# A change to a kernel

A Trainium2 kernel in Tile for eight cores. Each change is traced through the code before it is run; then its result is given, and at the end why.

## The inputs

From the reference program:

~~~python
kernel_name = 'mk_conv_seq_d2_conv_nhwc512_r4_9a4b52'
~~~

The reference program's inputs, by name, type and shape, before any split over the cores:

~~~text
x: bfloat16 [8, 56, 56, 128]
L0_conv_mlp_h1_w: bfloat16 [896, 448]
L0_conv_mlp_w1_w: bfloat16 [896, 448]
L0_conv_mlp_c_w: bfloat16 [128, 128]
L0_conv_reweight_h_w: bfloat16 [128, 128]
L0_conv_reweight_w_w: bfloat16 [128, 128]
L0_conv_param_h: bfloat16 [1, 448]
L0_conv_param_w: bfloat16 [1, 448]
L1_conv_wq: bfloat16 [128, 128]
L1_conv_bq: bfloat16 [128]
L1_conv_wk: bfloat16 [128, 128]
L1_conv_bk: bfloat16 [128]
L1_conv_wv: bfloat16 [128, 128]
L1_conv_bv: bfloat16 [128]
L1_conv_wo: bfloat16 [128, 128]
L1_conv_bo: bfloat16 [128]
L1_conv_ln_gamma: bfloat16 [128]
L1_conv_ln_beta: bfloat16 [128]
L1_conv_spatial_bias: bfloat16 [59, 59]
~~~

## The kernel

This version passes the check below. Parts that the changes do not touch are left out, as marked.

~~~python
import numpy as np
import ml_dtypes
import concourse.bass as bass
import concourse.tile as tile
from concourse import mybir
from contextlib import ExitStack
BF = mybir.dt.bfloat16
F16 = mybir.dt.float16
F32 = mybir.dt.float32
ACTF = mybir.ActivationFunctionType
ALU = mybir.AluOpType
PSUM = bass.MemoryType.PSUM
ENG = mybir.EngineType
H = 56
W = 56
C = 128
NG = 8
# ... lines 18 to 23 stand in the diff
def _constants():
    t = np.arange(448)
    ke = np.arange(226, 449, 2)
    ko = np.arange(225, 449, 2)
    cst = np.zeros((512, 4, 128), np.float64)
    for grp, ks in ((0, ke), (2, ko)):
        ang = 2 * np.pi * ((np.outer(t, ks)) % 896) / 896.0
        cst[:448, grp, :NF] = np.cos(ang)
        cst[:448, grp + 1, :NF] = -np.sin(ang)
    cst = cst.reshape(4, 128, 4, 128).transpose(1, 0, 2, 3)
    n = np.arange(448)
    dst = np.zeros((NF, 4, 480), np.float64)
    for grp, ks in ((0, ke), (2, ko)):
        ang = 2 * np.pi * ((np.outer(ks, 2 * n)) % 896) / 896.0
        wgt = np.where(ks == 448, 0.5, 1.0)[:, None]
        dst[:, grp, :448] = -wgt * np.cos(ang)
        dst[:, grp + 1, :448] = wgt * np.sin(ang)
    sel = np.zeros((128, 2, 56), np.float64)
    for hh in range(2):
        for w in range(56):
            sel[hh * 64 + w, hh, w] = 1.0
    b16 = ml_dtypes.bfloat16
    fold = np.concatenate([sel[:, 0] + sel[:, 1], sel[:, 0] - sel[:, 1]], axis=1)
    ident = np.concatenate([sel[:, 0], sel[:, 1]], axis=1)
    eye = np.eye(128)
    s4 = np.zeros((128, 4))
    for i in range(4):
        s4[32 * i + 16, i] = 1.0
# ... lines 52 to 54 left out
    ssel = np.tile(np.eye(16), (8, 1))
    small = np.concatenate([fold, ident, eye, s4, hsel, ssel], axis=1)
# ... lines 57 to 62 left out
def kernel(tc, ins, outs):
    nc = tc.nc
    with ExitStack() as st:
        _body(tc, nc, ins, outs[0], st)
def _body(tc, nc, ins, out, st):
    cst_np, dst_np, small_np = _constants()
    cst_d = nc.inline_tensor(cst_np, name="dft_fwd")
    dst_d = nc.inline_tensor(dst_np, name="dft_inv")
    small_d = nc.inline_tensor(small_np, name="sel_small")
    x = ins["x"]
    xt = x.tensor if isinstance(x, bass.AP) else x
    x_off = x.offset if isinstance(x, bass.AP) else 0
    def xap(off, dims):
        return bass.AP(xt, x_off + off, dims)
    keep = st.enter_context(tc.tile_pool(name="keep", bufs=1))
    RS = W * C
    small = keep.tile([128, 404], BF, name="small")
    fold = small[:, 0:112]
    ident = small[:, 112:224]
    eye = small[:, 224:352]
    s4 = small[:, 352:356]
    hsel = small[:, 356:388]
    ssel = small[:, 388:404]
    qT = [keep.tile([128, TOK], BF, name=f"qT{g}") for g in range(2)]
    kT = [keep.tile([128, TOK], BF, name=f"kT{g}") for g in range(2)]
    vA = keep.tile([128, 24, 8, 32], BF, name="vA")
    vH = keep.tile([128, 2, 8, 32], BF, name="vH")
    x1T = keep.tile([128, TOK], BF, name="x1T")
    x1k = keep.tile([128, TOK], BF, name="x1k")
    EA = keep.tile([128, 104, 88], BF, name="EA")
# ... lines 93 to 102 stand in the diff
    lim = keep.tile([1, 2], F32, name="lim")
    nmax = keep.tile([128, 8], F32, name="nmax")
    flag = keep.tile([128, 1], mybir.dt.int32, name="flag")
# ... lines 106 to 112 stand in the diff
    l0w = pro.enter_context(tc.tile_pool(name="l0w", bufs=2))
    psm = pro.enter_context(tc.tile_pool(name="psm", bufs=1, space=PSUM))
    ps = pro.enter_context(tc.tile_pool(name="psp", bufs=6, space=PSUM))
    def bank(dt=F32, shape=(128, 512)):
        return ps.tile(list(shape), dt, name="bank", tag="bank")
    X = [l0.tile([128, 28, C], BF, name=f"X{b}") for b in range(2)]
    par = l0.tile([1, 2, 448], BF, name="par")
    cst = l0.tile([128, 4, 4, 128], F16, name="cst")
    dst = l0.tile([NF, 4, 480], F16, name="dst")
    mlpf = [l0.tile([128, 28 * C], BF, name=f"mlp{b}", tag=f"mt{b}") for b in range(2)]
    mlp = [m[:, 0 : 7 * 448].rearrange("p (a n) -> p a n", a=7) for m in mlpf]
    wsm = l0.tile([128, 3, 128], BF, name="wsm")
    brow = l0.tile([1, 2, 128], BF, name="brow")
    mlp_names = ("L0_conv_mlp_h1_w", "L0_conv_mlp_w1_w")
    def mlp_load(eng, b):
        eng.dma_start(out=mlp[b], in_=ins[mlp_names[b]][:, :].rearrange("(a p) i -> p a i", p=128))
    sb = ins["L1_conv_spatial_bias"]
    warm = l0.tile([128, 256], BF, name="warm")
    nc.vector.memset(warm[:], 0.0)
    nc.vector.memset(ones[:], 1.0)
    nc.vector.memset(zrow[:], 0.0)
    nc.vector.memset(epst[:], 1e-5)
    nc.scalar.activation(lim[:, 0:1], ones[0:1, 0:1], ACTF.Exp)
    nc.gpsimd.dma_start(
        out=frow[:, 0:59], in_=sb[:, 0:1].rearrange("a b -> b a"), allow_slow_non_contiguous=True
    )
    nc.sync.dma_start(out=small[:], in_=small_d[:, :])
    nc.scalar.dma_start(out=X[1][56:64], in_=xap(0, [[RS, 8], [C, 28], [1, C]]))
    nc.sync.dma_start(out=X[1][120:128], in_=xap(0, [[RS, 8], [C, 28], [1, C]]))
    nc.scalar.dma_start(out=X[1][0:56], in_=xap(0, [[RS, 56], [C, 28], [1, C]]))
    nc.scalar.dma_start(out=par[:, 1, :], in_=ins["L0_conv_param_w"][:, :])
    nc.sync.dma_start(out=X[1][64:120], in_=xap(28 * C, [[RS, 56], [C, 28], [1, C]]))
    nc.gpsimd.dma_start(out=X[0][120:128], in_=xap(0, [[C, 8], [RS, 28], [1, C]]))
    nc.scalar.dma_start(out=X[0][64:120], in_=xap(28 * RS, [[C, 56], [RS, 28], [1, C]]))
    nc.scalar.dma_start(out=cst[:].rearrange("p a b c -> p (a b c)"), in_=cst_d[:, :])
    nc.sync.dma_start(out=X[0][0:64], in_=xap(0, [[C, 64], [RS, 28], [1, C]]))
    nc.scalar.dma_start(out=par[:, 0, :], in_=ins["L0_conv_param_h"][:, :])
    mlp_load(nc.scalar, 1)
    nc.scalar.dma_start(out=dst[:].rearrange("p a b -> p (a b)"), in_=dst_d[:, :])
    mlp_load(nc.scalar, 0)
    def build_tables(row, tag, pool):
        fe_d = nc.dram_tensor(f"fe_{tag}", [128], BF)
        f2_d = nc.dram_tensor(f"f2_{tag}", [127, 112], BF)
        nc.sync.dma_start(out=fe_d[:].unsqueeze(0), in_=row[:])
        f2 = pool.tile([64, 112], BF, name="f2")
        nc.sync.dma_start(out=f2[:, 55:112], in_=bass.AP(fe_d, 0, [[1, 64], [1, 57]]))
        nc.vector.tensor_copy(f2[:, 0:55], f2[:, 110:55:-1])
        nc.sync.dma_start(out=bass.AP(f2_d, 63 * 112, [[112, 64], [1, 112]]), in_=f2[:])
        nc.sync.dma_start(
            out=bass.AP(f2_d, 62 * 112, [[56, 2], [-112, 63], [1, 56]]),
            in_=bass.AP(f2_d, 64 * 112, [[56, 2], [112, 63], [1, 56]]),
        )
        def f2ap(x0, y0, dims):
            return bass.AP(f2_d, (63 + x0) * 112 + 55 + y0, dims)
        for a in range(8):
            nc.sync.dma_start(
                out=EA[16 * a : 16 * a + 16], in_=f2ap(-48 - a, -47, [[1, 16], [112, 104], [1, 88]])
            )
        for a in range(16):
            nc.sync.dma_start(
# ... lines 173 to 179 stand in the diff
    for i, nm in enumerate(("L0_conv_reweight_h_w", "L0_conv_reweight_w_w", "L0_conv_mlp_c_w")):
        nc.gpsimd.dma_start(out=wsm[:, i, :], in_=ins[nm][:, :])
    for i, nm in enumerate(("L1_conv_wq", "L1_conv_wk", "L1_conv_wv")):
        nc.gpsimd.dma_start(out=wqkv[:, i, :], in_=ins[nm][:, :])
# ... lines 184 to 191 stand in the diff
    for g in range(2):
        for i in range(4):
            r0 = 64 * g + 16 * i
            nc.gpsimd.dma_start(
                out=woP[32 * i : 32 * i + 16, g, :], in_=ins["L1_conv_wo"][r0 : r0 + 16, :]
            )
    nc.gpsimd.memset(vA[:], 0.0)
    nc.gpsimd.memset(vH[:], 0.0)
    nc.gpsimd.memset(vA[:, :, :, 16:17], 1.0)
    nc.gpsimd.memset(vH[0:64, 0, :, 16:17], 1.0)
    nc.gpsimd.memset(vH[64:128, 1, :, 16:17], 1.0)
    flip = [0]
    def evac(o, i):
        flip[0] ^= 1
        if flip[0]:
            nc.vector.tensor_copy(o, i)
        else:
            nc.scalar.copy(o, i)
    Xf = [l0.tile([128, 8 * 448 + 64], BF, name=f"Xg{b}") for b in range(2)]
    Xg = [f[:, 0 : 8 * 448].rearrange("p (g t) -> p g t", g=8) for f in Xf]
    for b in range(2):
        nc.vector.memset(Xf[b][:, 8 * 448 :], 0.0)
    def regroup(b):
        for q in range(2):
# ... lines 216 to 227 left out
    hsb = [(kT[1], qT[1])[b][:112, 0:1792].rearrange("p (f n) -> p f n", f=4) for b in range(2)]
    abT = l0c.tile([128, 2, 56], F32, name="abT")
    xT = l0c.tile([128, TOK], BF, name="xT")
# ... lines 231 to 239 left out
    def fold_in(b):
        for gh in range(2):
            for kt in range(4):
                rows_ = 128 if kt < 3 else 64
                p = bank()
# ... lines 245 to 256 left out
    def exp_tables():
        fe = l0.tile([1, 128], BF, name="fe")
        nc.vector.tensor_copy(frow[:, 59:128], frow[:, 58:59].to_broadcast([1, 69]))
        nc.scalar.activation(fe[:], frow[:], ACTF.Exp)
        nc.vector.tensor_reduce(lim[:, 0:1], frow[:], axis=mybir.AxisListType.X, op=ALU.max, apply_absolute_value=True)
        nc.vector.tensor_scalar(lim[:, 0:1], lim[:, 0:1], -3.9, 3.9 * 75.0, op0=ALU.mult, op1=ALU.add)
        nc.vector.tensor_scalar_max(lim[:, 0:1], lim[:, 0:1], 0.0)
        nc.vector.tensor_tensor(lim[:, 1:2], lim[:, 0:1], lim[:, 0:1], op=ALU.mult)
        build_tables(fe, "exp", l0)
    def thresholds(b):
        p = bank()
        row = par[:, b, :].rearrange("p (h g) -> p g h", g=8) if b else par[:, b, :]
        nc.tensor.matmul(p[:112, :448], lhsT=ones[:, 0:112], rhs=row, start=True, stop=True)
        nc.scalar.activation(thr[:, b, :], p[:112, :448], ACTF.Relu)
        nc.scalar.activation(thr[:, b, :], thr[:, b, :], ACTF.Square)
    def small_weights():
        for i in range(2):
            p = bank(BF, (128, 128))
            nc.tensor.transpose(p[:], wsm[:, i, :], eye)
            evac(wT[:, i, :], p[:])
        p = bank()
        nc.tensor.matmul(p[:, :128], lhsT=wsm[:, 2, :], rhs=eye, start=True, stop=False)
        nc.tensor.matmul(p[:, :128], lhsT=eye, rhs=eye, start=False, stop=True)
# ... lines 280 to 282 left out
        for i in range(2):
            nc.gpsimd.tensor_copy(
                wqk[:, i, :, :, 0:16], wqkv[:, i, :].rearrange("p (g i d) -> p g i d", g=2, i=4)
# ... lines 286 to 289 left out
        p = bank()
        for i in range(2):
            for g in range(2):
                nc.tensor.matmul(
                    p[:, 2 * i + g : 2 * i + g + 1],
                    lhsT=brp[:, i, g].rearrange("p i d -> p (i d)"),
                    rhs=ones[:, 0:1],
# ... lines 297 to 304 left out
        nc.vector.tensor_copy(bcol[:], p[:, 0:2])
        nc.vector.tensor_copy(bvc[:, :, 16:17], p[:, 2:4].unsqueeze(2))
        p = bank()
        for g in range(2):
            nc.tensor.matmul(p[0:32, 0:128], lhsT=bvc[:, g, :], rhs=woP[:, g, :], start=g == 0, stop=False)
        nc.tensor.matmul(p[0:32, 0:128], lhsT=e16[:], rhs=borow[:], start=False, stop=True)
        nc.vector.tensor_tensor(woP[0:32, 0, :], woP[0:32, 0, :], p[0:32, 0:128], op=ALU.add)
    def mlp_transpose(b):
        for nt, (n0, nn) in enumerate(NT):
            p = bank(BF, (128, 896))
            for ob in range(7):
                nc.tensor.transpose(
                    p[:, ob * 128 : ob * 128 + 128], mlpf[b][:, 448 * ob + n0 : 448 * ob + n0 + 128], eye
                )
            evac(mlpT[b][:nn, nt, :], p[:nn, :])
    def x_transpose():
        for j in range(7):
            p = bank()
# ... lines 323 to 327 left out
    def spectrum(b):
        hs = hsb[b]
        for par_i in range(2):
            pr = bank()
            pi = bank()
            for ri, pp in enumerate((pr, pi)):
# ... lines 334 to 343 left out
            nc.scalar.activation(s0[:], pr[:112, :448], ACTF.Square)
            nc.scalar.activation(s1[:], pi[:112, :448], ACTF.Square)
            nc.vector.tensor_add(s0[:], s0[:], s1[:])
            nc.vector.tensor_tensor(s1[:], s0[:], thr[:, b, :], op=ALU.is_lt)
            for ri, pp in enumerate((pr, pi)):
                nc.vector.scalar_tensor_tensor(
                    hs[:, 2 * par_i + ri, :], pp[:112, :448], 1.0 / 448.0, s1[:], op0=ALU.mult, op1=ALU.mult
                )
    def inverse(b):
        for nt, (n0, nn) in enumerate(NT):
            p = bank()
            for grp in range(4):
                nc.tensor.matmul(
                    p[:, :448],
                    lhsT=dst[:, grp, n0 : n0 + 128],
                    rhs=hsb[b][:, grp, :],
                    start=grp == 0,
# ... lines 361 to 373 left out
    def mix(b):
        tokf = (l0, l0c)[b == 0].tile([128, 28 * C], BF, name=f"tok{b}", tag=f"mt{b}")
        tok[b] = tokf[:].rearrange("p (j c) -> p j c", j=28)
        for g in range(8):
            p = bank()
            for nt, (n0, nn) in enumerate(NT):
# ... lines 380 to 389 left out
    def warmup(n, rhs):
        for _ in range(n):
            nc.tensor.matmul(pmean[0][:, : rhs.shape[1]], lhsT=warm[:, 0:128], rhs=rhs, start=True, stop=True)
    def mean_x(b):
        for j in range(28):
            nc.tensor.matmul(
                pmean[b][:, :56], lhsT=X[b][:, j, :], rhs=fold[:, 0:56], start=j == 0, stop=False,
                skip_group_check=True,
            )
    def mean_tok(b):
        for j in range(28):
            nc.tensor.matmul(
                pmean[b][:, :56], lhsT=tok[b][:, j, :], rhs=fold[:, 0:56], start=False, stop=j == 27,
                skip_group_check=True,
            )
    def mean_weights(b):
        mz = kT[0][:, 0:960].rearrange("p (t n) -> p t n", t=4)
        nc.gpsimd.memset(mz, 0.0)
        for nt, (n0, nn) in enumerate(NT):
            p = bank()
# ... lines 410 to 413 left out
            nc.scalar.copy(mz[:nn, nt, 112:128], p[:nn, 0:16])
        return mz
    def mean_rec(b, mz):
        for g in range(8):
            for nt, (n0, nn) in enumerate(NT):
                nc.tensor.matmul(
# ... lines 420 to 424 left out
                    skip_group_check=True,
                )
    def mean_close(b):
        mT = l0w.tile([128, 56], BF, name="mT", tag="mT")
        nc.vector.tensor_scalar(mT[:], pmean[b][:, :56], 1.0 / 56.0, None, op0=ALU.mult)
        pa = bank()
        nc.tensor.matmul(pa[:, :56], lhsT=wT[:, b, :], rhs=mT[:], start=True, stop=True)
        nc.scalar.copy(abT[:, b, :], pa[:, :56])
    def pre_sum(b, j, view, pb=bank):
        p = pb()
# ... lines 435 to 465 left out
    tA = l0c.tile([128, TOK], BF, name="tA", tag="u0")
    tB = l0c.tile([128, TOK], BF, name="tB", tag="u1")
    for j in range(7):
        src = pre_sum(1, j, wview)
        sc = abT[:, 0, :].rearrange("p (ww j i) -> p j i ww", ww=2, j=7)[:, j].unsqueeze(3).to_broadcast([128, 4, 2, 56])
        nc.vector.tensor_tensor(wview(tB[:], j), src, sc, op=ALU.mult)
    mix(0)
    def combine(j, src=None):
        if src is None:
            src = pre_sum(0, j, hview)
        sc = abT[:, 1, :].rearrange("p (hh j i) -> p j i hh", hh=2, j=7)[:, j].unsqueeze(3).to_broadcast([128, 4, 2, 56])
        nc.vector.tensor_tensor(hview(tA[:], j), src, sc, op=ALU.mult)
    def finish_x1(j, add, copy, edge):
        sl = slice(j * QC, j * QC + QC)
        add.tensor_tensor(x1T[:, sl], tA[:, sl], tB[:, sl], op=ALU.add)
        xv = x1T[:, sl].rearrange("p (a w) -> p a w", a=8)
        copy(
            x1k[:, 384 * j : 384 * j + 384].rearrange("p (t a b) -> p a t b", t=3, a=8),
            xv[:, :, 0:48].rearrange("p a (t b) -> p a t b", t=3)[:, :, :, ::-1],
        )
        edge(x1k[:, 2688 + 64 * j : 2752 + 64 * j].rearrange("p (a b) -> p a b", a=8), xv[:, :, 48:56][:, :, ::-1])
    def make_k(pb, j, g, copy=nc.vector.tensor_copy):
        n0, n1 = 384 * j, 384 * j + 384 if j < 7 else TOK
        p = pb()
        nc.tensor.matmul(
            p[:, : n1 - n0],
            lhsT=wqk[:, 1, g].rearrange("p i d -> p (i d)"),
            rhs=x1k[:, n0:n1],
            start=True,
# ... lines 495 to 510 stand in the diff
            kt = 3 * j + i
            nc.tensor.matmul(
                p[:, i * 128 : i * 128 + 128],
                lhsT=x1k[:, 128 * kt : 128 * kt + 128],
                rhs=wqkv[:, 2, :],
                start=True,
                stop=True,
            )
        copy(vA[:, 3 * j : 3 * j + 3, :, 0:16], p[:, :384].rearrange("p (t h d) -> p t h d", t=3, h=8))
    def make_vh(pb):
        p = pb()
        for i in range(2):
            nc.tensor.matmul(
                p[64 * i : 64 * i + 64, 0:128], lhsT=x1k[:, 3072:3136], rhs=wqkv[:, 2, :], start=True, stop=True
            )
        for i in range(2):
            nc.vector.tensor_copy(
                vH[64 * i : 64 * i + 64, i, :, 0:16],
                p[64 * i : 64 * i + 64, 0:128].rearrange("p (h d) -> p h d", h=8),
            )
    vcopy, acopy, pcopy = nc.vector.tensor_copy, nc.scalar.copy, nc.gpsimd.tensor_copy
    pre = [pre_sum(0, j, hview) for j in range(6)]
# ... lines 533 to 539 stand in the diff
    finish_x1(1, nc.vector, pcopy, pcopy)
    combine(4, pre[4])
    combine(5, pre[5])
    combine(6)
    finish_x1(2, nc.vector, pcopy, pcopy)
    for j in range(3, 7):
        finish_x1(j, nc.gpsimd if j > 3 else nc.vector, pcopy, pcopy)
    pro.close()
    att = ExitStack()
    wk = att.enter_context(tc.tile_pool(name="wk", bufs=4, reuse_waits="tile"))
    wk1 = att.enter_context(tc.tile_pool(name="wk1", bufs=2, reuse_waits="tile"))
    pS = att.enter_context(tc.tile_pool(name="pS", bufs=2, space=PSUM, reuse_waits="tile"))
# ... lines 552 to 575 stand in the diff
        if kt < 21:
            hb, wc_ = kt // 3, kt % 3
# ... lines 578 to 583 stand in the diff
    def score(n):
# ... lines 585 to 591 stand in the diff
                for x_, kt in enumerate(kts):
                    nc.tensor.matmul(
                        sp[:, u, nq * x_ : nq * x_ + nq],
                        lhsT=kT[g][32 * i : 32 * i + 32, 128 * kt : 128 * kt + 128],
                        rhs=qT[g][32 * i : 32 * i + 32, q0 : q0 + nq],
                        start=True,
# ... lines 598 to 621 stand in the diff
            while v < nu and grp[v][:3] == grp[u][:3]:
# ... lines 623 to 642 stand in the diff
        pm_of[n] = pm
    def po_tile(b, g):
# ... lines 645 to 666 stand in the diff
                        lhsT=vA[:, kt, 4 * g + i, :],
                        rhs=pm[:, u, nq * x_ : nq * x_ + nq],
                        start=g == 0 and kt == 0,
# ... lines 670 to 690 stand in the diff
            inc = cc.remote_dma_broadcast_einops(every[:], stage, remote_sem=recv, repeat="R p f -> S p R f")
            cc.wait_inc(recv, inc, acquire=[every[:]])
        nc.sync.dma_start(
# ... lines 694 to 802 stand in the diff
    def norms(j, pb):
        sl = slice(j * QC, j * QC + QC)
        tiles = (qT[0], qT[1], kT[0], kT[1])
        sq = wk1.tile([128, 4, QC], BF, name="sq", tag="sq", bufs=1)
        for t, src in enumerate(tiles):
            nc.vector.tensor_tensor(sq[:, t, :], src[:, sl], src[:, sl], op=ALU.mult)
            yield 1
        yield 2
        p = pb()
        for t in range(4):
            nc.tensor.matmul(p[32 * t : 32 * t + 32, :QC], lhsT=hsel, rhs=sq[:, t, :], start=True, stop=True)
        nc.vector.tensor_reduce(nmax[:, j : j + 1], p[:, :QC], axis=mybir.AxisListType.X, op=ALU.max)
        yield 1
    def raise_flag():
        nm = wk1.tile([128, 1], BF, name="nm", bufs=1)
        nc.vector.tensor_reduce(nm[:], nmax[:, 0:7], axis=mybir.AxisListType.X, op=ALU.max)
        yield 1
        p = spare(0)()
        nc.tensor.matmul(p[0:1, 0:128], lhsT=nm[:], rhs=eye, start=True, stop=True)
        row = wk1.tile([1, 128], F32, name="row", bufs=1)
        nc.vector.tensor_copy(row[:], p[0:1, 0:128])
        yield 2
        top = wk1.tile([1, 2], F32, name="top", bufs=1)
        fl1 = wk1.tile([1, 8], BF, name="fl1", bufs=1)
        nc.vector.tensor_tensor(row[:, 0:64], row[:, 0:64], row[:, 64:128], op=ALU.mult)
        nc.vector.tensor_reduce(top[:, 0:1], row[:, 0:64], axis=mybir.AxisListType.X, op=ALU.max)
        nc.vector.tensor_tensor(top[:, 1:2], top[:, 0:1], lim[:, 1:2], op=ALU.is_lt)
        nc.vector.tensor_scalar(
            fl1[:], top[:, 1:2].to_broadcast([1, 8]), -1.0, 1.0, op0=ALU.mult, op1=ALU.add
        )
        yield 2
        p = spare(0)()
        nc.tensor.matmul(p[:, 0:8], lhsT=ones[:, 0:128], rhs=fl1[:], start=True, stop=True)
        fl = wk1.tile([128, 8], BF, name="fl", bufs=1)
        nc.vector.tensor_copy(fl[:], p[:, 0:8])
        yield 2
        fla = wk1.tile([128, 8, 8], BF, name="fla", bufs=1)
        with tc.collective(replica_groups=[list(range(8))], shared_outs=[fla[:]], sems=1) as cc:
            (recv,) = cc.sems
            inc = cc.remote_dma_broadcast_einops(fla[:], fl[:], remote_sem=recv, repeat="R p f -> S p R f")
            cc.wait_inc(recv, inc, acquire=[fla[:]])
        fl2 = wk1.tile([128, 8], F32, name="fl2", bufs=1)
        nc.gpsimd.tensor_copy(fl2[:], fla[:, :, 0])
        for w in (4, 2, 1):
            nc.gpsimd.tensor_tensor(fl2[:, 0:w], fl2[:, 0:w], fl2[:, w : 2 * w], op=ALU.add)
        nc.gpsimd.tensor_copy(flag[:], fl2[:, 0:1])
# ... lines 849 to 875 stand in the diff
            yield from norms(b + 1, spare(0))
            if b + 1 == HB:
                yield from raise_flag()
        return run
    def start_finish(b, g):
        q0, nq = blocks[b]
        jobs.append(
# ... lines 883 to 889 stand in the diff
        todo = [lambda b: make_v(b, 0, vcopy)]
        for j in range(1, 8):
            todo.append(lambda b, j=j: make_k(b, j, 0))
            todo.append(lambda b, j=j: make_v(b, j, vcopy))
        for n, item in enumerate(todo):
            item(spare(n % 2))
# ... lines 896 to 902 stand in the diff
            yield 3
        make_vh(pb)
        yield 3
    active = []
    def tick():
        while jobs:
            active.append([0, jobs.pop(0)])
        for e in list(active):
            if e[0] > 0:
                e[0] -= 1
                if e[0] > 0:
                    continue
            try:
                e[0] = next(e[1])
            except StopIteration:
                active.remove(e)
    MD = 8
    def delay(n):
        return max(0, MD - max(0, n - 20) // 5)
    def guarded():
        with ExitStack() as es:
            gp = es.enter_context(tc.tile_pool(name="gp", bufs=1))
            gw = es.enter_context(tc.tile_pool(name="gw", bufs=2))
            gS = es.enter_context(tc.tile_pool(name="gS", bufs=4, space=PSUM))
            gO = es.enter_context(tc.tile_pool(name="gO", bufs=1, space=PSUM))
            f4 = gp.tile([1, 128], BF, name="f4")
            nc.vector.tensor_scalar(f4[:], frow[:], 4.0, None, op0=ALU.mult)
            build_tables(f4, "raw", gp)
            stages = gp.tile([128, NCHUNK, 512], BF, name="stages")
            one = gp.tile([128, 128], BF, name="one")
            shift = gp.tile([128, QC], BF, name="shift")
            nc.vector.memset(one[:], 1.0)
            nc.vector.memset(shift[:], 0.0)
            with tc.For_i(0, NCHUNK, 1) as c:
                cols = bass.ds(c * QC, QC)
                drow = bass.ds(c * 8, 56)
                qc = [gp.tile([128, QC], BF, name=f"qc{g}") for g in range(2)]
                xc = gp.tile([128, QC], BF, name="xc")
# ... lines 941 to 943 left out
                for g in range(2):
                    nc.vector.tensor_copy(qc[g][:], qT[g][:, cols])
                nc.vector.tensor_copy(xc[:], x1T[:, cols])
                nc.vector.tensor_copy(ta[:], EA[:, drow, :])
                nc.vector.tensor_copy(tb[:], EB[:, drow, :])
                nc.vector.tensor_copy(th[:], EH[0:64, bass.ds(c * 8, 8), :])
# ... lines 950 to 957 left out
                def scores(g, i, kt, shift=None):
                    r = 128 if kt < 24 else 64
                    p = gS.tile([128, 512], F32, name="gs", tag="gs")
                    nc.tensor.matmul(
                        p[:r, :QC],
                        lhsT=kT[g][32 * i : 32 * i + 32, 128 * kt : 128 * kt + r],
# ... lines 964 to 967 left out
                    nc.tensor.matmul(p[:r, :QC], lhsT=eye[:r, :r], rhs=biases(kt), start=False, stop=shift is None)
                    if shift is not None:
                        nc.tensor.matmul(p[:r, :QC], lhsT=one[:, 0:r], rhs=shift, start=False, stop=True)
# ... lines 971 to 973 left out
                for g in range(2):
                    po = gO.tile([128, 512], F32, name="gpo", tag=f"gpo{g}")
                    for i in range(4):
                        top = gw.tile([128, QC], F32, name="top", tag="top")
                        for kt in range(25):
                            r, p = scores(g, i, kt)
                            if kt == 0:
                                nc.vector.tensor_copy(top[:], p[:, :QC])
                            else:
                                nc.vector.tensor_tensor(top[:r], top[:r], p[:r, :QC], op=ALU.max)
                        tob = gw.tile([128, QC], BF, name="tob", tag="tob")
                        nc.vector.tensor_copy(tob[:], top[:])
                        pm_ = misc()
                        for t in range(4):
                            nc.tensor.matmul(
                                pm_[:112, 128 * t : 128 * t + 128],
                                lhsT=tob[:, 112 * t : 112 * t + 112],
                                rhs=eye,
# ... lines 992 to 1001 left out
                        nc.vector.tensor_scalar(m4[:], m4[:], -1.0, None, op0=ALU.mult)
                        pn = misc()
                        for t in range(4):
                            nc.tensor.matmul(
                                pn[0:1, 112 * t : 112 * t + 112],
                                lhsT=m4[:, t : t + 1],
                                rhs=eye[:112, :112],
# ... lines 1009 to 1011 left out
                        nc.vector.tensor_copy(shift[0:1, :], pn[0:1, :QC])
                        for kt in range(25):
                            r, p = scores(g, i, kt, shift[:])
                            pe = gw.tile([128, QC], BF, name="pe", tag="pe")
                            nc.scalar.activation(pe[:r], p[:r, :QC], ACTF.Exp, scale=0.25)
                            vv = vA[:, kt, 4 * g + i, :] if kt < 24 else vH[0:64, 0, 4 * g + i, :]
                            nc.tensor.matmul(
                                po[32 * i : 32 * i + 32, :QC],
# ... lines 1020 to 1023 left out
                                skip_group_check=True,
                            )
                    for _ in finish(
                        0, g, QC, po, gw, misc, xc, tuple,
                        lambda stage: nc.vector.tensor_copy(
                            stages[:, bass.ds(c, 1), :], stage.unsqueeze(1)
# ... lines 1030 to 1032 left out
            for c in range(NCHUNK):
                gather_out(QC * c, QC, stages[:, c, :], gw)
    jobs.append(produce())
# ... lines 1036 to 1058 left out
~~~

## The check

Each version is built for the chip and then run in the instruction-level simulator with its race detector on. The run must end, and the outputs must be finite and agree with the reference within bounds. A version can fail by a data race, a semaphore race, a deadlock, NaN or inf, wrong values, a read of memory that it has not written, or a refusal by the build. The simulator fills memory that was never written with NaN and refuses most reads of bytes that still belong to an earlier tile. Tile gives a tile its slot at its first write; tiles of one tag take their slots in the order in which the code first writes them, while other ready work may be reordered; a deadlock over slots is found when the kernel is built.

## Change 1, to the kernel above

~~~diff
--- before.py
+++ after.py
@@ -18,6 +18,7 @@
 NF = 112
 TOK = H * W
 QC = 448
+QW = 504
 NCHUNK = TOK // QC
 def input_shard_spec():
     return {"x": (("core_a", "core_b", "hbm"), None, None, None)}
@@ -93,10 +94,10 @@
     EB = keep.tile([128, 104, 56], BF, name="EB")
     EH = keep.tile([128, 56, 56], BF, name="EH")
     woP = keep.tile([128, 2, 128], BF, name="woP")
-    gam = keep.tile([112, 128], BF, name="gam")
-    bet = keep.tile([112, 128], BF, name="bet")
+    gam = keep.tile([128, 128], BF, name="gam")
+    bet = keep.tile([128, 128], BF, name="bet")
     zrow = keep.tile([1, 512], BF, name="zrow")
-    epst = keep.tile([112, 1], F32, name="epst")
+    epst = keep.tile([128, 1], F32, name="epst")
     borow = keep.tile([1, 128], BF, name="borow")
     ones = keep.tile([1, 448], BF, name="ones")
     frow = keep.tile([1, 128], BF, name="frow")
@@ -106,7 +107,7 @@
     wqk = keep.tile([128, 2, 2, 4, 32], BF, name="wqk")
     wqkv = keep.tile([128, 3, 128], BF, name="wqkv")
     bcol = keep.tile([128, 2], F32, name="bcol")
-    neghalf = keep.tile([112, 4], F32, name="neghalf")
+    neghalf = keep.tile([128, 4], F32, name="neghalf")
     l0c = st.enter_context(tc.tile_pool(name="l0c", bufs=1))
     pro = ExitStack()
     l0 = pro.enter_context(tc.tile_pool(name="l0", bufs=1))
@@ -173,7 +174,7 @@
                 out=EB[8 * a : 8 * a + 8], in_=f2ap(-48 - a, -55, [[1, 8], [112, 104], [1, 56]])
             )
         for a in range(16):
-            off = -48 - a if a < 8 else -44 - (a - 8)
+            off = -48 - a % 8
             nc.sync.dma_start(
                 out=EH[8 * a : 8 * a + 8], in_=f2ap(off, -55, [[1, 8], [112, 56], [1, 56]])
             )
@@ -184,8 +185,8 @@
     nc.gpsimd.dma_start(out=brow[:, 0, :], in_=ins["L1_conv_bq"][:].unsqueeze(0))
     nc.gpsimd.dma_start(out=borow[:], in_=ins["L1_conv_bo"][:].unsqueeze(0))
     nc.gpsimd.dma_start(out=brow[:, 1, :], in_=ins["L1_conv_bv"][:].unsqueeze(0))
-    nc.gpsimd.dma_start(out=gam[:], in_=ins["L1_conv_ln_gamma"][:].partition_broadcast(112))
-    nc.gpsimd.dma_start(out=bet[:], in_=ins["L1_conv_ln_beta"][:].partition_broadcast(112))
+    nc.gpsimd.dma_start(out=gam[:], in_=ins["L1_conv_ln_gamma"][:].partition_broadcast(128))
+    nc.gpsimd.dma_start(out=bet[:], in_=ins["L1_conv_ln_beta"][:].partition_broadcast(128))
     nc.gpsimd.memset(neghalf[:], -0.5)
     nc.gpsimd.memset(wqk[:], 0.0)
     nc.gpsimd.memset(woP[:], 0.0)
@@ -495,16 +496,16 @@
             stop=True,
         )
         copy(kT[g][:, n0:n1], p[:, : n1 - n0])
-    def make_q(pb, j, g, on_act=False):
-        sl = slice(j * QC, j * QC + QC)
+    def make_q(pb, q0, nq, g, on_act=False):
+        sl = slice(q0, q0 + nq)
         p = pb()
         nc.tensor.matmul(
-            p[:, :448], lhsT=wqk[:, 0, g].rearrange("p i d -> p (i d)"), rhs=x1T[:, sl], start=True, stop=True
+            p[:, :nq], lhsT=wqk[:, 0, g].rearrange("p i d -> p (i d)"), rhs=x1T[:, sl], start=True, stop=True
         )
         if on_act:
-            nc.scalar.activation(qT[g][:, sl], p[:, :448], ACTF.Identity, bias=bcol[:, g : g + 1])
+            nc.scalar.activation(qT[g][:, sl], p[:, :nq], ACTF.Identity, bias=bcol[:, g : g + 1])
         else:
-            nc.vector.tensor_scalar_add(qT[g][:, sl], p[:, :448], bcol[:, g : g + 1])
+            nc.vector.tensor_scalar_add(qT[g][:, sl], p[:, :nq], bcol[:, g : g + 1])
     def make_v(pb, j, copy):
         p = pb()
         for i in range(3):
@@ -533,7 +534,7 @@
     combine(0, pre[0])
     combine(1, pre[1])
     finish_x1(0, nc.vector, vcopy, acopy)
-    make_q(bank, 0, 0, True)
+    make_q(bank, 0, QC, 0, True)
     make_k(bank, 0, 0, acopy)
     combine(2, pre[2])
     combine(3, pre[3])
@@ -552,24 +553,23 @@
     pO = att.enter_context(tc.tile_pool(name="pO", bufs=1, space=PSUM, reuse_waits="tile"))
     def spare(g):
         return lambda: pO.tile([128, 512], F32, name="pmisc", tag=f"po{g}")
-    blocks = [(QC * b, QC) for b in range(NCHUNK - 1)]
-    blocks += [(TOK - QC, QC // 2), (TOK - QC // 2, QC // 2)]
-    HB = NCHUNK - 1
+    blocks = [(0, QC)] + [(QC + QW * b, QW) for b in range(5)] + [(QC + 5 * QW, QW // 3)]
+    HB = len(blocks) - 1
     units = []
     for b, (_, nq) in enumerate(blocks):
-        w = QC // nq
+        w = QW // nq
         full = [[(b, g, tuple(range(kt, kt + w)), i) for kt in range(0, 24, w) for i in range(4)] for g in range(2)]
-        edge = [(b, 2, (24,), i) for i in range(4)]
-        units += [full[0], edge if b <= HB else [], full[1]]
+        edge = [(b, 2, (24,), i) for i in (range(4) if b < HB else (0, 3))]
+        units.append(full[0] + edge + full[1])
     steps = []
-    lead = sum(units[: 3 * HB], [])
-    for part in [lead] + units[3 * HB :]:
+    for part in [units[0], sum(units[1:], [])]:
         steps += [part[n : n + 3] for n in range(0, len(part), 3)]
+    def edge_heads(b, i):
+        return (i,) if b < HB else (0, 1, 2) if i == 0 else (3, 3, 3)
     po_of = {}
     ctx_of = {}
     pm_of = {}
     jobs = []
-    pmh = wk1.tile([128, 4, QC], BF, name="pmh", bufs=1)
     def window(kt, b):
         q0, nq = blocks[b]
         r0, nr = q0 // 56, nq // 56
@@ -578,6 +578,8 @@
             dh = r0 - 8 * hb + 48
             dw = 32 - 16 * wc_
             return EA[:, dh : dh + nr, dw : dw + 56]
+        if kt == 24:
+            return EH[:, r0 : r0 + nr, :]
         dh = r0 - 16 * (kt - 21) + 48
         return EB[:, dh : dh + nr, :]
     pr_of = {}
@@ -585,7 +587,8 @@
         grp = steps[n]
         nu = len(grp)
         sp = pS.tile([128, 3, 512], F32, name="sp", tag="sp")
-        pr = pr_of[n] = wk.tile([128, 3, QC], BF, name="pr", tag="pr", bufs=11)
+        pr = pr_of[n] = wk.tile([128, 3, QW], BF, name="pr", tag="pr", bufs=11)
+        wide = QC if grp[0][0] == 0 else QW
         for u, (b, g, kts, i) in enumerate(grp):
             q0, nq = blocks[b]
             if g < 2:
@@ -598,24 +601,21 @@
                         stop=True,
                     )
             else:
-                for gg in range(2):
-                    for hf in range(2):
+                for x_, h in enumerate(edge_heads(b, i)):
+                    for gg in range(2):
                         nc.tensor.matmul(
-                            sp[64 * hf : 64 * hf + 64, u, 224 * gg : 224 * gg + 224],
-                            lhsT=kT[gg][32 * i : 32 * i + 32, 3072:3136],
-                            rhs=qT[gg][32 * i : 32 * i + 32, q0 + 224 * hf : q0 + 224 * hf + 224],
+                            sp[64 * gg : 64 * gg + 64, u, nq * x_ : nq * x_ + nq],
+                            lhsT=kT[gg][32 * h : 32 * h + 32, 3072:3136],
+                            rhs=qT[gg][32 * h : 32 * h + 32, q0 : q0 + nq],
                             start=True,
                             stop=True,
                         )
-        nc.scalar.activation(pr[:, :nu, :], sp[:, :nu, :QC], ACTF.Exp, scale=0.25)
+        nc.scalar.activation(pr[:, :nu, :wide], sp[:, :nu, :wide], ACTF.Exp, scale=0.25)
     def weigh(n):
         grp = steps[n]
         nu = len(grp)
         pr = pr_of.pop(n)
-        if grp[0][:2] == (HB, 2):
-            pm = pmh[:, grp[0][3] : grp[0][3] + nu, :]
-        else:
-            pm = wk.tile([128, 3, QC], BF, name="pm", tag="pm", bufs=5)
+        pm = wk.tile([128, 3, QW], BF, name="pm", tag="pm", bufs=5)
         u = 0
         while u < nu:
             v = u
@@ -623,20 +623,12 @@
                 v += 1
             b, g, kts, _ = grp[u]
             nq = blocks[b][1]
-            if g < 2:
-                for x_, kt in enumerate(kts):
-                    sl = slice(nq * x_, nq * x_ + nq)
-                    nc.vector.tensor_tensor(
-                        pm[:, u:v, sl].rearrange("p u (r w) -> p u r w", w=56),
-                        pr[:, u:v, sl].rearrange("p u (r w) -> p u r w", w=56),
-                        window(kt, b).unsqueeze(1).to_broadcast([128, v - u, nq // 56, 56]),
-                        op=ALU.mult,
-                    )
-            else:
+            for x_ in range(QW // nq):
+                sl = slice(nq * x_, nq * x_ + nq)
                 nc.vector.tensor_tensor(
-                    pm[:, u:v, :].rearrange("p u (x r w) -> p (u x) r w", x=2, r=4),
-                    pr[:, u:v, :].rearrange("p u (x r w) -> p (u x) r w", x=2, r=4),
-                    EH[:, 8 * b : 8 * b + 4, :].unsqueeze(1).to_broadcast([128, 2 * (v - u), 4, 56]),
+                    pm[:, u:v, sl].rearrange("p u (r w) -> p u r w", w=56),
+                    pr[:, u:v, sl].rearrange("p u (r w) -> p u r w", w=56),
+                    window(kts[x_] if g < 2 else 24, b).unsqueeze(1).to_broadcast([128, v - u, nq // 56, 56]),
                     op=ALU.mult,
                 )
             u = v
@@ -645,22 +637,11 @@
         if (b, g) not in po_of:
             po_of[(b, g)] = pO.tile([128, 512], F32, name="po", tag=f"po{g}")
         return po_of[(b, g)]
-    def edge_values(b, i, gg, hf, cols, src, start, stop):
-        nc.tensor.matmul(
-            po_tile(b, gg)[32 * i : 32 * i + 32, cols],
-            lhsT=vH[:, hf, 4 * gg + i, :],
-            rhs=src[:, 224 * gg : 224 * gg + 224],
-            start=start,
-            stop=stop,
-            skip_group_check=True,
-        )
     def back(n):
         pm = pm_of.pop(n)
         for u, (b, g, kts, i) in enumerate(steps[n]):
             nq = blocks[b][1]
             if g < 2:
-                if b > HB and g == 1 and kts[0] == 0:
-                    edge_values(b, i, 1, 1, slice(0, nq), pmh[:, i, :], True, False)
                 for x_, kt in enumerate(kts):
                     nc.tensor.matmul(
                         po_tile(b, g)[32 * i : 32 * i + 32, :nq],
@@ -670,21 +651,27 @@
                         stop=g == 1 and kt == 23,
                         skip_group_check=True,
                     )
-                if b > HB and g == 0 and kts[-1] == 23:
-                    edge_values(b, i, 0, 1, slice(0, nq), pmh[:, i, :], False, True)
-                if kts[-1] == 23 and i == 3 and (g == 1 or b > HB):
-                    start_finish(b, g)
+                if kts[-1] == 23 and i == 3 and g == 1:
+                    start_finish(b, 1)
             else:
-                for gg in range(2):
-                    for hf in range(QC // 224 if b < HB else 1):
-                        edge_values(
-                            b, i, gg, hf, slice(224 * hf, 224 * hf + 224), pm[:, u, :],
-                            gg == 1 and hf == 0, gg == 0 and (hf == 1 or b == HB),
+                heads = edge_heads(b, i)
+                for x_, h in enumerate(heads):
+                    if h in heads[:x_]:
+                        continue
+                    for gg in range(2):
+                        nc.tensor.matmul(
+                            po_tile(b, gg)[32 * h : 32 * h + 32, :nq],
+                            lhsT=vH[:, gg, 4 * gg + h, :],
+                            rhs=pm[:, u, nq * x_ : nq * x_ + nq],
+                            start=gg == 1,
+                            stop=gg == 0,
+                            skip_group_check=True,
                         )
                 if i == 3:
                     start_finish(b, 0)
     def gather_out(q0, nq, stage, pool):
-        nt = nq // 112
+        nt = -(-nq // 128)
+        R = nq // nt
         every = pool.tile([128, 8, 128 * nt], BF, name="every", tag=f"every{nt}", bufs=2 if nt == 4 else 1)
         with tc.collective(replica_groups=[list(range(8))], shared_outs=[every[:]], sems=1) as cc:
             (recv,) = cc.sems
@@ -694,109 +681,115 @@
             out=bass.AP(
                 out.tensor if isinstance(out, bass.AP) else out,
                 q0 * C,
-                [[128 * nt, 112], [TOK * C, 8], [1, 128 * nt]],
+                [[128 * nt, R], [TOK * C, 8], [1, 128 * nt]],
             ),
-            in_=every[:112],
+            in_=every[:R],
         )
     def stage_tile(pool, nt):
         stage = pool.tile([128, 128 * nt], BF, name="stage", tag=f"stage{nt}")
-        nc.gpsimd.memset(stage[96:128, :], 0.0)
+        nc.gpsimd.memset(stage[64:128, :], 0.0)
         return stage[:]
     def project(o, ctx, g, t, start, stop, skip=False):
-        nc.tensor.matmul(o, lhsT=ctx[:, t :: ctx.shape[1] // 112], rhs=woP[:, g, :], start=start, stop=stop, skip_group_check=skip)
+        nc.tensor.matmul(o, lhsT=ctx[:, t :: -(-ctx.shape[1] // 128)], rhs=woP[:, g, :], start=start, stop=stop, skip_group_check=skip)
     def finish(b, g, nq, po, pool, spare, xs, after, gather_out, last=None):
-        nt = nq // 112
-        gap = 2 if b < HB - 1 else 1
+        nt = -(-nq // 128)
+        R = nq // nt
+        every_t = 1 if b < HB - 1 else 2
         tail = last is not None and g == 1
-        cr = pool.tile([128, QC], BF, name="cr", tag="cr")[:, :nq]
+        cr = pool.tile([128, QW], BF, name="cr", tag="cr")[:, :nq]
         if tail:
-            nc.vector.tensor_copy(cr[:, :112], po[:, :112])
-            nc.scalar.copy(cr[:, 112:], po[:, 112:nq])
+            nc.vector.tensor_copy(cr[:, :R], po[:, :R])
+            nc.scalar.copy(cr[:, R:], po[:, R:nq])
         else:
             nc.vector.tensor_copy(cr, po[:, :nq])
         yield 3
         pd = spare()
         for t in range(nt):
             nc.tensor.matmul(
-                pd[:112, 4 * t : 4 * t + 4], lhsT=cr[:, 112 * t : 112 * t + 112], rhs=s4, start=True, stop=True
-            )
-        rf = pool.tile([112, 16], F32, name="rf", tag="rf")[:, : 4 * nt]
-        nc.vector.reciprocal(rf, pd[:112, : 4 * nt])
-        rc = pool.tile([112, 16, 32], BF, name="rc", tag="rc")
-        nc.vector.tensor_copy(rc[:, : 4 * nt], rf.unsqueeze(2).to_broadcast([112, 4 * nt, 32]))
+                pd[:R, 4 * t : 4 * t + 4], lhsT=cr[:, R * t : R * t + R], rhs=s4, start=True, stop=True
+            )
+        rf = pool.tile([128, 16], F32, name="rf", tag="rf")[:R, : 4 * nt]
+        nc.vector.reciprocal(rf, pd[:R, : 4 * nt])
+        rc = pool.tile([128, 16, 32], BF, name="rc", tag="rc")
+        nc.vector.tensor_copy(rc[:R, : 4 * nt], rf.unsqueeze(2).to_broadcast([R, 4 * nt, 32]))
         yield 3
         pb = spare()
         for t in range(nt):
             nc.tensor.matmul(
-                pb[:, 112 * t : 112 * t + 112],
-                lhsT=rc[:, 4 * t : 4 * t + 4].rearrange("p i d -> p (i d)"),
-                rhs=eye[:112, :112],
+                pb[:, R * t : R * t + R],
+                lhsT=rc[:R, 4 * t : 4 * t + 4].rearrange("p i d -> p (i d)"),
+                rhs=eye[:R, :R],
                 start=True,
                 stop=True,
             )
-        cn = pool.tile([128, QC], BF, name="cn", tag=f"cn{g}")[:, :nq]
+        cn = pool.tile([128, QW], BF, name="cn", tag=f"cn{g}")[:, :nq]
         nc.vector.tensor_tensor(cn, cr, pb[:, :nq], op=ALU.mult)
         ctx_of[(b, g)] = cn
-        yield 3
+        yield 3 if b < HB - 1 else 2
         if g == 0:
             yield from after()
             return
-        stt = pool.tile([112, 4, 6], F32, name="stt", tag="stt")
-        mv = pool.tile([112, 4, 2], F32, name="mv", tag="mv")
-        rstd = pool.tile([112, 4], F32, name="rstd", tag="rstd")
-        y = pool.tile([112, 4, 128], F32, name="y", tag="y", bufs=1)
+        stt = pool.tile([128, 4, 6], F32, name="stt", tag="stt")
+        mv = pool.tile([128, 4, 2], F32, name="mv", tag="mv")
+        rstd = pool.tile([128, 4], F32, name="rstd", tag="rstd")
+        y = pool.tile([128, 4, 128], F32, name="y", tag="y", bufs=1)
         if tail:
             pj, stage = last
             for t in range(nt):
-                project(pj[:112, 128 * t : 128 * t + 128], cn, 1, t, False, True, True)
+                project(pj[:R, 128 * t : 128 * t + 128], cn, 1, t, False, True, True)
             for t in range(nt):
-                nc.vector.bn_stats(stt[:, t, :], pj[:112, 128 * t : 128 * t + 128])
-                nc.vector.bn_aggr(mv[:, t, :], stt[:, t, :])
-            nc.scalar.activation(rstd[:, :nt], mv[:, :nt, 1], ACTF.Sqrt, bias=epst[:])
+                nc.vector.bn_stats(stt[:R, t, :], pj[:R, 128 * t : 128 * t + 128])
+                nc.vector.bn_aggr(mv[:R, t, :], stt[:R, t, :])
+            nc.scalar.activation(rstd[:R, :nt], mv[:R, :nt, 1], ACTF.Sqrt, bias=epst[:R])
             for t in range(nt):
                 nc.vector.scalar_tensor_tensor(
-                    y[:, t, :], pj[:112, 128 * t : 128 * t + 128], mv[:, t, 0:1], gam[:],
+                    y[:R, t, :], pj[:R, 128 * t : 128 * t + 128], mv[:R, t, 0:1], gam[:R],
                     op0=ALU.subtract, op1=ALU.mult,
                 )
                 if t == nt - 1:
-                    nc.vector.reciprocal(rstd[:, :nt], rstd[:, :nt])
+                    nc.vector.reciprocal(rstd[:R, :nt], rstd[:R, :nt])
             for t in range(nt):
                 nc.vector.scalar_tensor_tensor(
-                    stage[:112, 128 * t : 128 * t + 128], y[:, t, :], rstd[:, t : t + 1], bet[:],
+                    stage[:R, 128 * t : 128 * t + 128], y[:R, t, :], rstd[:R, t : t + 1], bet[:R],
                     op0=ALU.mult, op1=ALU.add,
                 )
             gather_out(stage)
             return
         pj = spare()
         for t in range(nt):
-            o = pj[:112, 128 * t : 128 * t + 128]
+            o = pj[:R, 128 * t : 128 * t + 128]
             project(o, ctx_of[(b, 0)], 0, t, True, False)
             project(o, cn, 1, t, False, False)
             nc.tensor.matmul(o, lhsT=xs[:, t::nt], rhs=eye, start=False, stop=True)
-            yield gap
-        rs = pool.tile([112, 4, 128], F32, name="rs", tag="rs", bufs=1)
-        nc.vector.tensor_copy(rs[:, :nt].rearrange("p t c -> p (t c)"), pj[:112, : 128 * nt])
+            if every_t == 1:
+                yield 2
+            elif t % 2 == 1:
+                yield 1
+        rs = pool.tile([128, 4, 128], F32, name="rs", tag="rs", bufs=1)
+        nc.vector.tensor_copy(rs[:R, :nt].rearrange("p t c -> p (t c)"), pj[:R, : 128 * nt])
         yield 2
         for t in range(nt):
-            nc.vector.bn_stats(stt[:, t, :], rs[:, t, :])
-            nc.vector.bn_aggr(mv[:, t, :], stt[:, t, :])
-            yield 1
-        nc.gpsimd.tensor_scalar(rstd[:, :nt], mv[:, :nt, 1], 1e-5, None, op0=ALU.add)
-        nc.gpsimd.tensor_tensor(rstd[:, :nt], rstd[:, :nt], neghalf[:, :nt], op=ALU.pow)
+            nc.vector.bn_stats(stt[:R, t, :], rs[:R, t, :])
+            nc.vector.bn_aggr(mv[:R, t, :], stt[:R, t, :])
+            if t % every_t == every_t - 1:
+                yield 1
+        nc.gpsimd.tensor_scalar(rstd[:R, :nt], mv[:R, :nt, 1], 1e-5, None, op0=ALU.add)
+        nc.gpsimd.tensor_tensor(rstd[:R, :nt], rstd[:R, :nt], neghalf[:R, :nt], op=ALU.pow)
         yield 3
         for t in range(nt):
             nc.vector.tensor_scalar(
-                y[:, t, :], rs[:, t, :], mv[:, t, 0:1], rstd[:, t : t + 1], op0=ALU.subtract, op1=ALU.mult
-            )
-            yield 1
+                y[:R, t, :], rs[:R, t, :], mv[:R, t, 0:1], rstd[:R, t : t + 1], op0=ALU.subtract, op1=ALU.mult
+            )
+            if t % every_t == every_t - 1:
+                yield 1
         nc.gpsimd.tensor_tensor(
-            y[:, :nt], y[:, :nt], gam[:].unsqueeze(1).to_broadcast([112, nt, 128]), op=ALU.mult
+            y[:R, :nt], y[:R, :nt], gam[:R].unsqueeze(1).to_broadcast([R, nt, 128]), op=ALU.mult
         )
         stage = stage_tile(pool, nt)
         nc.gpsimd.tensor_tensor(
-            stage[:112].rearrange("p (t c) -> p t c", t=nt),
-            y[:, :nt],
-            bet[:].unsqueeze(1).to_broadcast([112, nt, 128]),
+            stage[:R].rearrange("p (t c) -> p t c", t=nt),
+            y[:R, :nt],
+            bet[:R].unsqueeze(1).to_broadcast([R, nt, 128]),
             op=ALU.add,
         )
         gather_out(stage)
@@ -849,27 +842,27 @@
     last_of = []
     def open_last(b):
         q0, nq = blocks[b]
-        nt = nq // 112
+        nt = -(-nq // 128)
+        R = nq // nt
         xs = x1T[:, q0 : q0 + nq]
         pj = spare(0)()
         last_of.extend((pj, stage_tile(wk1, nt)))
         nc.tensor.matmul(
-            pj[:112, : 128 * nt], lhsT=ones[:, 0:112], rhs=zrow[:, : 128 * nt], start=True, stop=False,
+            pj[:R, : 128 * nt], lhsT=ones[:, 0:R], rhs=zrow[:, : 128 * nt], start=True, stop=False,
             skip_group_check=True,
         )
         for t in range(nt):
-            o = pj[:112, 128 * t : 128 * t + 128]
+            o = pj[:R, 128 * t : 128 * t + 128]
             nc.tensor.matmul(o, lhsT=xs[:, t::nt], rhs=eye, start=False, stop=False, skip_group_check=True)
             project(o, ctx_of[(b, 0)], 0, t, False, False, True)
             yield 1
     def after_half(b):
         def run():
-            if b > HB:
+            if b == HB:
                 yield from open_last(b)
-            if b >= HB:
                 return
             for g in range(2):
-                make_q(spare(0), b + 1, g)
+                make_q(spare(0), *blocks[b + 1], g)
                 yield 3
             if b == 1:
                 yield from norms(0, spare(0))
@@ -883,7 +876,7 @@
             finish(
                 b, g, nq, po_of.pop((b, g)), wk1, spare(g), x1T[:, q0 : q0 + nq], after_half(b),
                 lambda stage: gather_out(q0, nq, stage, wk1),
-                last_of if b > HB else None,
+                last_of if b == HB else None,
             )
         )
     def early():
@@ -896,7 +889,7 @@
             yield
     def produce():
         pb = spare(1)
-        make_q(pb, 0, 1)
+        make_q(pb, 0, QC, 1)
         yield 3
         for j in (7, 0, 1, 2, 3, 4, 5, 6):
             make_k(pb, j, 1)
~~~

### Trace

1. Hunks in order.
 - `QW = 504` is added.
 - `gam`, `bet`, `epst` and `neghalf` grow from 112 to 128 partitions.
 - `EH` loses the 4-row shift of its upper half.
 - The `gam`/`bet` broadcasts become 128 wide.
 - `make_q` takes `(q0, nq)`, and its call sites follow.
 - `blocks`, `HB`, `units`, `steps` and the new `edge_heads` re-cut the queries. `pmh` goes.
 - `window` gains kt 24.
 - `score` widens `pr` to 504 and puts edge keys of group `gg` on partitions `64*gg`.
 - `weigh` uses one path, and `edge_values` is folded into `back`.
 - `gather_out`, `stage_tile`, `project` and `finish` use `nt = ceil(nq/128)` and `R = nq // nt`, with fewer yields near the end.
 - `open_last`, `after_half` and `start_finish` move to `b == HB`.

2. Blocks by hand: (0,448), (448,504), (952,504), (1456,504), (1960,504), (2464,504), (2968,168). The end is 3136 = TOK and HB = 6. The values of `w` are 1, 1, …, 3. Block 0 has 96+4+96 = 196 units, so 66 steps, the last with one unit. The rest is 980+66 = 1046 units. Block 0 never shares a step with another block, so `wide` is 448 there. Elsewhere every unit fills 504 columns, 3·168 in block 6.

3. Does the Exp read unwritten PSUM? In block 6 the edge unit i=0 writes x_=0,1,2 at columns 0, 168 and 336. Unit i=3 has heads `(3, 3, 3)` and writes the same three ranges. Both `gg` halves are written, so all 128 partitions by 504 columns are covered. In the last step `nu` is 2, and only `:nu` is read. 504 fp32 is 2016 bytes, inside one bank.

4. Table indices. `EH[:, r0 : r0 + nr, :]` ends at 53+3 = 56, its size. For `EA`, `dh` peaks at 53+48 = 101 with nr=3, ending at 104, the size. The `EB` maximum is the same, and the minimum for block 0 is 0. With `off = -48 - a % 8` both halves of `EH` hold the same relation, which matches partitions 64–127 now holding the same keys for `gg=1`. The guarded path reads `EH[0:64, ...]`, where a < 8 is unchanged.

5. Edge values. `lhsT=vH[:, gg, 4 * gg + h, :]`: the slice `vH[:,0]` is non-zero on rows 0–63 and `vH[:,1]` on rows 64–127, by `make_vh` and the memsets. So gg=0 takes the lower half of `pm` and gg=1 the upper, agreeing with `score`. For po1, `start=gg == 1` opens each head's 32-partition quadrant, and full[1] then accumulates. For po0, kt 0 opens and the edge closes. In block 6 heads 0, 1, 2 and 3 each go once, because `if h in heads[:x_]` skips the repeats. Sums are right.

6. Row tiles in `score`. The matmul is
 `sp[64 * gg : 64 * gg + 64, u, nq * x_ : nq * x_ + nq]` with `lhsT=kT[gg][32 * h : 32 * h + 32, 3072:3136]`. K is 32, so the row tile follows `32 * h`. In blocks 0–5 one unit has one `h`, so a bank receives a single row tile, and heads differ only between banks `u`. In block 6, i=0, the list is (0,1,2), all in bank `u`:
 - h=0: rows 0–31, outputs 0–63 then 64–127, columns 0–167;
 - h=1: rows 32–63, the same output partitions, columns 168–335;
 - h=2: rows 64–95, columns 336–503.

 Does anything order h=0 against h=1? They share no bytes, have no intervening access by another engine, and sit on the same queue. The Trainium skill's TensorE page says matmuls in distinct row groups run concurrently, starting about 4 ns apart. Its PSUM page says different row tiles may not access one bank at once, that software must keep them apart, and that two such writes to one bank × quadrant raise a collision at four or more fp32 columns. Here there are 168 columns. Between h=0 gg=0 and h=1 gg=0 stands only h=0 gg=1, which occupies rows 0–31 and so does not block rows 32–63. Tile gives two TensorE instructions queue order only. No line closes this.

7. Did the earlier text have it? The removed edge code kept one `i` per `u`, with two `gg` and two `hf` from the same 32 rows. Full units keep one `i` per bank, with several `kts`. The mixing of heads in one bank comes in with `edge_heads`, only in block 6.

8. Score before `make_q`? `after_half(b)` makes block b+1's q about 8 to 12 ticks after the edges. The next block's score comes about 32 steps later, less a lag of at most 8. For `norms(b+1)`, columns up to 448(b+2) are needed and 448+504(b+1), or 3136, are present. The indices 0..6 are all covered.

9. Slots of po0/po1. The tightest place is finish(5,1) against `po_tile(6, 1)`. Block 5's last unit is 979 of the second part, its step 326. Block 6's edges are units 1012–1013, step 337, so 11 later. The yields are 3+3+2, then `pj`, then 1+1, so the `rs` copy comes at tick 10. It precedes the new po1 tile by one step. For po0 at block 5, yields 8, then `make_q` 6, norms 7 and the flag 5 put the last `spare(0)` near tick 26, against roughly 32. At block 0 the lag shrinks by about 4, leaving about 29 ticks against the last `spare(0)` at 21. The main loop is left out, but nothing printed closes a cycle.

10. `finish` shapes. R is 112, 126 and 84; nt is 4, 4 and 2. `t :: nt` gives R columns each time. The gather writes token q0+p·nt+t, consistent. `stage[64:128]` is zeroed and then `:R` is written, so the upper rows are defined for the broadcast. `rc`, `stt`, `mv`, `rstd` and `y` are all read on `:R` only. `gam[:R]`, `epst[:R]` and `neghalf[:R]` lie in initialised ranges. `open_last` fills `last_of` at about tick 8 of finish(6,0). finish(6,1) starts about 11 steps later and unpacks later still.

11. Space per partition. `pr` is 11·3024 = 33264 and `pm` 5·3024 = 15120. `keep` sums to about 93300. The printed `l0c` tiles come to 26432: abT 448, xT, tA and tB 6272 each, mt0 7168. `wk1` is near 40650, with every4 16384 and every2 4096. The sum is about 208770, against roughly 208 KiB = 212992. It fits on the printed lines. Hidden `l0c` tiles cannot be added. The net growth is about 2.4 KiB, since 3584 bytes of `pmh` are removed.

12. Weighing. Arithmetic, coverage, indices and slot order hold. The one open place is step 6: three row tiles writing one PSUM bank and the same quadrants with only queue order, on every run of block 6. If the detector models row-tile concurrency, that is a bank conflict; if it treats TensorE writes as serial, the version passes with right values. Space is a lesser risk. The forecast is a PSUM bank conflict, held with moderate confidence.

Verdict before the run: it fails with a data race (chance of passing: 45 in 100).

### Result

The version failed with a data race.

~~~text
concourse.bass_interp.WorkerRaceCondition: Worker process crashed during simulation: 1 (exit code 1), 2 (exit code 1), 3 (exit code 1), 4 (exit code 1), 5 (exit code 1), 6 (exit code 1), 7 (exit code 1), 8 (exit code 1)
Worker 1 raised bass_rust.PsumBankConflict: PSUM bank conflict (core 0): PE WRITE(sp_6691) and the earlier PE WRITE(sp_6691) both use PSUM bank 4, partitions 0-31, and nothing orders them: the earlier instruction is PE instruction #6932 and engine PE is only synchronized with PE instructions through #6862. PSUM collision: two Tensor Engine matmuls from different row tiles (stationary operands at SBUF partitions 0 and 32, tiling mode 32x64) write the same PSUM bank quadrant (partitions 0-63 and 0-63) without ordering. The PE array runs different row tiles of one tiling mode concurrently; on trn [cut]
Prior Instruction I-6696 :  PE Matmult out=[dt.float32@sp_6691_set+512:[[1536, 64], [1, 168]]] in=[dt.bfloat16@qT0_98_set+2968:[[3136, 32], [1, 168]], dt.bfloat16@kT0_100_set+3072:[[3136, 32], [1, 64]]] start_tensor_calc=True stop_tensor_calc=True tile_size=(32, 64) tile_position=(0, 0) ldweights=False  layer=timed_kernel
Current Instruction I-6698 :  PE Matmult out=[dt.float32@sp_6691_set+680:[[1536, 64], [1, 168]]] in=[dt.bfloat16@qT0_98_set+103320:[[3136, 32], [1, 168]], dt.bfloat16@kT0_100_set+103424:[[3136, 32], [1, 64]]] start_tensor_calc=True stop_tensor_calc=True tile_size=(32, 64) tile_position=(32, 0) ldweights=False  layer=timed_kernel
Prior Instruction Traceback:
File "kernel.py", line 67, in kernel
_body(tc, nc, ins, outs[0], st)
File "kernel.py", line 1038, in _body
score(n)
File "kernel.py", line 606, in score
nc.tensor.matmul(
~~~

## Trying a fix

Step 6 found this fault: I-6696 and I-6698 are heads 0 and 1 of block 6 (columns +2968, stationary partitions 0 and 32), written at +512 and +680, 168 columns apart in one bank of sp_6691. The repair gives each head its own unit, hence its own bank.

~~~diff
--- before.py
+++ after.py
@@ -560,5 +560,5 @@
         w = QW // nq
         full = [[(b, g, tuple(range(kt, kt + w)), i) for kt in range(0, 24, w) for i in range(4)] for g in range(2)]
-        edge = [(b, 2, (24,), i) for i in (range(4) if b < HB else (0, 3))]
+        edge = [(b, 2, (24,), i) for i in range(4)]
         units.append(full[0] + edge + full[1])
     steps = []
@@ -566,5 +566,5 @@
         steps += [part[n : n + 3] for n in range(0, len(part), 3)]
     def edge_heads(b, i):
-        return (i,) if b < HB else (0, 1, 2) if i == 0 else (3, 3, 3)
+        return (i,) * (QW // blocks[b][1])
     po_of = {}
     ctx_of = {}
~~~

Every unit now writes its bank from one row tile, and three repeats of its head in block 6 still fill all 504 columns for the Exp. The second part grows from 1046 to 1048 units, so from 349 to 350 steps. Edges occupy steps 337 and 338, and the first write of po1 stays at step 337. No tile grows. The risk left is a later fault hidden by the first, in the left-out main loop. Chance of passing: 77 in 100.

The patched version passed the check.

The run confirms the cure in the simulator; the patched version was not run on a chip. Both hunks were tested together. What is given up is the packing of block 6's four edge heads into two units: there are now four, and heads 0, 1 and 2 are also scored three times. No order was added. The printed code shows no other bank mixing 32-row operands from different row groups; the left-out lines cannot be judged by reading.

## Why change 1 failed

The deciding rule is on the Trainium skill's PSUM page: different row tiles of the array must not write one bank × quadrant at the same time, and software must keep them apart. Neither disjoint columns nor queue order does so within one tiling mode.

Before the change, one head `i` per bank `u` protected the edge scores: all matmuls into a bank read the same 32 rows.

A chip would be harmed: that page gives measured error 1004 for such writes at four or more fp32 columns, and each write here has 168.

The trace in hindsight. The forecast was right. Steps 6 and 7 decided it, and both hold.

Two figures slip without consequence. In step 11 the printed `wk1` tiles come to 40458 bytes, not near 40650, so the printed total is about 208570 before padding. In step 4 the minimum of 0 for block 0 is that of `EA`; for `EB` it is 16.

Step 12's doubt about the detector is settled by the message. Step 11's space doubt and step 9's slot order are settled too: a shortage of space or a deadlock over slots would have stopped the build, and this version was built and ran. Step 8's timing leans on the left-out main loop; the patched version passed with right values, which bears it out.

To carry over. When a change packs several small-K matmuls of one tiling mode into one quadrant of one PSUM bank, check that their stationary operands start in the same row group, or that a real wait or an explicit drain keeps the writes apart. Disjoint output columns and queue order do not separate different row tiles of one tiling mode in one bank quadrant.
